# Per-row dequantisation factors and the deferred down-weight quantisation in the vector engine's tile schedule of the gated FFN

A Trainium2 kernel in raw Bass, reviewed for correctness before it was run.

## The reference

~~~python
import numpy as np
import jax
import jax.numpy as jnp
def _softmax(x, axis=-1):
    return jax.nn.softmax(x, axis=axis)
def _gelu(x):
    return jax.nn.gelu(x, approximate=True)
def _silu(x):
    return jax.nn.silu(x)
def _sigmoid(x):
    return jax.nn.sigmoid(x)
def _layernorm(x, axis=-1, eps=1e-05):
    m = jnp.mean(x, axis=axis, keepdims=True)
    v = jnp.var(x, axis=axis, keepdims=True)
    return (x - m) / jnp.sqrt(v + eps)
def _scatter_add(tgt, idx, src, axis=0):
    return tgt.at[idx].add(src)
def _segment_sum(src, seg, n):
    return jax.ops.segment_sum(src, seg, n)
kernel_name = 'mk_cond_seq_d1_seqx_r4_5a38b0'
def setup_inputs(seed: int=0):
    np.random.seed(seed)
    _w = jnp.asarray
    def _rec_inputs():
        import jax
        import jax.numpy as jnp
        _rk = jax.random.key(seed)
        x = -0.0003929 + 0.9999 * jax.random.normal(jax.random.fold_in(_rk, 1), (16, 256, 256), jnp.float32)
        _lenS = 256 - jax.random.randint(jax.random.fold_in(_rk, 7), (16,), 0, max(1, 256 // 4) + 1, jnp.int32)
        _lenS2 = 256 - jax.random.randint(jax.random.fold_in(_rk, 8), (16,), 0, max(1, 256 // 4) + 1, jnp.int32)
        cond_256 = -0.0209273 + 1.04763 * jax.random.normal(jax.random.fold_in(_rk, 11), (16, 64), jnp.float32)
        return (x, cond_256)
    x, cond_256 = _rec_inputs()
    def _L0_cond_setup():
        import jax, jax.numpy as jnp
        import numpy as np
        EPS = 1e-06
        def act_quant(x):
            scale = 127.0 / jnp.clip(jnp.max(jnp.abs(x), axis=-1, keepdims=True), 1e-05, None)
            return jnp.clip(jnp.round(x * scale), -128.0, 127.0) / scale
        def weight_quant(w):
            scale = 1.0 / jnp.clip(jnp.mean(jnp.abs(w)), 1e-05, None)
            return jnp.clip(jnp.round(w * scale), -1.0, 1.0) / scale
        key = jax.random.key(seed)
        k0, k1, k2, k3, k4 = jax.random.split(key, 5)
        B, S, D, FF, C = (4, 1024, 256, 1024, 64)
        return {'x': jax.random.normal(k0, (B, S, D), jnp.float32), 'cond': jax.random.normal(k1, (B, C), jnp.float32), 'norm_w': jax.random.normal(k2, (D, C), jnp.float32) * 0.02, 'up_w': jax.random.normal(k3, (2 * FF, D), jnp.float32) * 0.02, 'down_w': jax.random.normal(k4, (D, FF), jnp.float32) * 0.02}
    _L0_cond_all = _L0_cond_setup()
    _L0_cond_in = {k: v for k, v in _L0_cond_all.items() if k in ('norm_w', 'up_w', 'down_w')}
    del _L0_cond_all
    return {'x': x, 'cond_256': cond_256, 'L0_cond_norm_w': _L0_cond_in['norm_w'], 'L0_cond_up_w': _L0_cond_in['up_w'], 'L0_cond_down_w': _L0_cond_in['down_w']}
def reference(x, cond_256, L0_cond_norm_w, L0_cond_up_w, L0_cond_down_w):
    import jax
    import jax.numpy as jnp
    def _L0_cond_ref(x, cond, norm_w, up_w, down_w):
        import jax, jax.numpy as jnp
        import numpy as np
        EPS = 1e-06
        def act_quant(x):
            scale = 127.0 / jnp.clip(jnp.max(jnp.abs(x), axis=-1, keepdims=True), 1e-05, None)
            return jnp.clip(jnp.round(x * scale), -128.0, 127.0) / scale
        def weight_quant(w):
            scale = 1.0 / jnp.clip(jnp.mean(jnp.abs(w)), 1e-05, None)
            return jnp.clip(jnp.round(w * scale), -1.0, 1.0) / scale
        scale = cond @ norm_w.T + 1.0
        ms = jnp.mean(x * x, axis=-1, keepdims=True)
        h = x * (scale[:, None, :] * jax.lax.rsqrt(ms + EPS))
        u = h @ up_w.T
        val, gate = jnp.split(u, 2, axis=-1)
        h = val * jax.nn.gelu(gate, approximate=False)
        hq = h + jax.lax.stop_gradient(act_quant(h) - h)
        wq = down_w + jax.lax.stop_gradient(weight_quant(down_w) - down_w)
        y = hq @ wq.T
        return y + x
    x = _L0_cond_ref(x, cond_256, L0_cond_norm_w, L0_cond_up_w, L0_cond_down_w)
    return x
_drawn_inputs = setup_inputs
def setup_inputs(seed=0):
    import zlib
    import numpy as np
    out = dict(_drawn_inputs(seed))
    spreads = {}
    factors = {'cond_256': 8.0, 'L0_cond_norm_w': 8.0}
    for name, (base, spread) in spreads.items():
        noise = np.random.default_rng([zlib.crc32(name.encode()), seed]).standard_normal(out[name].shape)
        drawn = base * np.exp(spread * noise) if base else spread * noise
        out[name] = jnp.asarray(drawn.astype(out[name].dtype))
    for name, factor in factors.items():
        out[name] = (out[name] * factor).astype(out[name].dtype)
    return out
~~~

## The kernel before

This version read memory that it had not written, or went out of bounds:

~~~text
RuntimeError: Attempt to read data for sbuf tensor down_factor (id: 42) accessed memory that's uninitialized
~~~

~~~python
from contextlib import ExitStack
import concourse.bass as bass
from concourse import mybir
P = 128
F32 = mybir.dt.float32
F32R = mybir.dt.float32r
BF16 = mybir.dt.bfloat16
I32 = mybir.dt.int32
ALU = mybir.AluOpType
ACT = mybir.ActivationFunctionType
AX = mybir.AxisListType
EPS = 1e-6
CLIP = 1e-5
QMAX = 127.0
ROUND = 1.5 * 2.0 ** 23
RSQRT_SEED = float(0x5F3759DF)
RSQRT_STEPS = 4
def gated_ffn(nc, x_rows, x_cols, cond_t, norm_t, up_t, down_t, out_rows):
    bodies, _, K, body_tokens = x_cols.shape
    batches, _, per_batch, D = x_rows.shape
    C = cond_t.shape[0]
    UP_BLOCKS, BLOCK = up_t.shape[1], up_t.shape[3]
    HALVES = UP_BLOCKS // 2
    FF = HALVES * BLOCK
    FCH = FF // P
    TILES = body_tokens // P
    ROWS = TILES // per_batch
    TOK = per_batch * P
    assert K * P == D and FCH * P == FF and bodies * ROWS == batches
    with ExitStack() as ctx:
        def sb(name, shape, dt):
            return ctx.enter_context(nc.sbuf_tensor(name, shape, dt))
        def psum(name, shape, dt):
            return ctx.enter_context(nc.psum_tensor(name, shape, dt))
        def sem(name):
            return ctx.enter_context(nc.semaphore(name))
        x_sb = sb("x_sb", [P, batches, per_batch, D], F32)
        xt_sb = sb("xt_sb", [P, bodies, K, body_tokens], F32)
        up_sb = sb("up_sb", [P, UP_BLOCKS, K, BLOCK], F32)
        down_sb = sb("down_sb", [P, FCH, D], F32)
        cond_sb = sb("cond_sb", [C, batches], F32)
        norm_sb = sb("norm_sb", [C, K, P], F32)
        up_hi = sb("up_hi", [P, UP_BLOCKS, K, BLOCK], F32R)
        up_lo = sb("up_lo", [P, UP_BLOCKS, K, BLOCK], F32R)
        xs_hi = sb("xs_hi", [P, ROWS, K, TOK], F32R)
        xs_lo = sb("xs_lo", [P, ROWS, K, TOK], F32R)
        down_round = sb("down_round", [P, FCH, D], F32)
        down_abs = sb("down_abs", [P, FCH, D], F32)
        down_q = sb("down_q", [P, FCH, D], BF16)
        h_q = sb("h_q", [P, 2, FCH, P], BF16)
        gelu = sb("gelu", [P, HALVES, BLOCK], F32)
        h = sb("h", [P, 2, FF + 1], F32)
        h_round = sb("h_round", [P, 2, FF], F32)
        h_int = sb("h_int", [P, 2, FF], BF16)
        scale_sb = sb("scale_sb", [P, K, batches], F32)
        ones = sb("ones", [P, P], F32)
        round_bias = sb("round_bias", [P, 1], F32)
        square = sb("square", [P, TILES, D], F32)
        sumsq = sb("sumsq", [P, TILES], F32)
        ms = sb("ms", [P, TILES], F32)
        rs = sb("rs", [P, TILES], F32)
        rs_quant = sb("rs_quant", [P, TILES], F32)
        rs_next = sb("rs_next", [P, TILES], F32)
        newton = sb("newton", [P, TILES], F32)
        absmax = sb("absmax", [P, 1], F32)
        rowmax = sb("rowmax", [P, 1], F32)
        inverse = sb("inverse", [P, 1], F32)
        quant = sb("quant", [P, 2], F32)
        dequant = sb("dequant", [P, 2], F32)
        down_sum = sb("down_sum", [P, 1], F32)
        down_mean = sb("down_mean", [P, 1], F32)
        down_scale = sb("down_scale", [P, 1], F32)
        down_factor = sb("down_factor", [P, 1], F32)
        gate_ps = [psum(f"gate_ps{c}", [P, BLOCK], F32) for c in range(HALVES)]
        val_ps = [psum(f"val_ps{c}", [P, BLOCK], F32) for c in range(HALVES)]
        setup_ps = psum("setup_ps", [P, 512], F32)
        y_ps = [psum(f"y_ps{n}", [P, 512], F32) for n in range(2)]
        cond_loaded = sem("cond_loaded")
        up_loaded = [sem(f"up_loaded{n}") for n in range(UP_BLOCKS)]
        down_loaded = sem("down_loaded")
        xt_loaded = sem("xt_loaded")
        x_loaded = sem("x_loaded")
        stored = sem("stored")
        sp_passed = sem("sp_passed")
        pool_passed = sem("pool_passed")
        ones_ready = sem("ones_ready")
        bias_ready = sem("bias_ready")
        scale_ps_ready = sem("scale_ps_ready")
        scale_ready = sem("scale_ready")
        up_hi_ready = sem("up_hi_ready")
        up_lo_ready = sem("up_lo_ready")
        down_sum_ready = sem("down_sum_ready")
        down_sum_ps_ready = sem("down_sum_ps_ready")
        down_step = sem("down_step")
        down_q_ready = sem("down_q_ready")
        sumsq_ready = sem("sumsq_ready")
        newton_step = sem("newton_step")
        ms_ready = sem("ms_ready")
        rs_ready = sem("rs_ready")
        xs_hi_ready = sem("xs_hi_ready")
        xs_ready = sem("xs_ready")
        gate_ready = sem("gate_ready")
        val_ready = sem("val_ready")
        gelu_ready = sem("gelu_ready")
        h_ready = sem("h_ready")
        absmax_ready = sem("absmax_ready")
        rowmax_ready = sem("rowmax_ready")
        inverse_ready = sem("inverse_ready")
        quant_ready = sem("quant_ready")
        dequant_ready = sem("dequant_ready")
        round_ready = sem("round_ready")
        h_int_ready = sem("h_int_ready")
        turned = sem("turned")
        y_ready = sem("y_ready")
        y_done = sem("y_done")
        block = ctx.enter_context(nc.Block())
        def wait_alone(engine, semaphore, value, passed):
            engine.wait_ge(semaphore, value)
            engine.sem_inc(passed, 1)
        @block.sync
        def _(sp):
            def load_body(i):
                sp.dma_start(xt_sb[:, bass.ds(i, 1), :, :].rearrange("p o k t -> p (o k t)"),
                             x_cols[bass.ds(i, 1)].rearrange("o p k t -> p (o k t)"))\
                    .then_inc(xt_loaded, 16)
                sp.dma_start(x_sb[:, bass.ds(i * ROWS, ROWS), :, :],
                             x_rows[bass.ds(i * ROWS, ROWS)].rearrange("b p j d -> p b j d"))\
                    .then_inc(x_loaded, 16)
            def store_row(b):
                sp.wait_ge(y_done, (b + 1) * per_batch)
                sp.dma_start(out_rows[bass.ds(b, 1)].rearrange("o p j d -> (o p) (j d)"),
                             x_sb[:, bass.ds(b, 1), :, :].rearrange("p o j d -> p (o j d)")).then_inc(stored, 16)
            def turn(t, slot, reused):
                if reused:
                    wait_alone(sp, y_ready, t - 1, sp_passed)
                wait_alone(sp, h_int_ready, t + 1, sp_passed)
                sp.dma_start_transpose(h_q[:, slot, :, :], h_int[:, slot, :]).then_inc(turned, 16)
            def body(i, first, last):
                if not last:
                    sp.wait_ge(xt_loaded, 16 * (i + 1))
                    sp.wait_ge(x_loaded, 16 * (i + 1))
                    load_body(i + 1)
                for j in range(TILES):
                    turn(i * TILES + j, j % 2, not (first and j < 2))
                    if j % per_batch == 1 and not (first and j == 1):
                        store_row(i * ROWS + j // per_batch - 1)
            sp.dma_start(cond_sb[:, :], cond_t).then_inc(cond_loaded, 16)
            sp.dma_start(norm_sb[:, :, :], norm_t).then_inc(cond_loaded, 16)
            sp.dma_start(up_sb[:, 0, :, :], up_t[:, 0, :, :]).then_inc(up_loaded[0], 16)
            load_body(0)
            for n in range(1, UP_BLOCKS):
                sp.dma_start(up_sb[:, n, :, :], up_t[:, n, :, :]).then_inc(up_loaded[n], 16)
            sp.dma_start(down_sb[:, :, :], down_t).then_inc(down_loaded, 16)
            body(0, True, False)
            with sp.Fori(1, bodies - 1) as i:
                body(i, False, False)
            body(bodies - 1, False, True)
            store_row(batches - 1)
            sp.wait_ge(stored, 16 * batches)
        @block.gpsimd
        def _(pool):
            def rsqrt(i):
                v, y = ms[:, :], rs_next[:, :]
                steps = 1 + 4 * RSQRT_STEPS
                pool_wait(sumsq_ready, (i + 1) * TILES)
                nc.gpsimd.tensor_scalar(v, sumsq[:, :], 1.0 / D, EPS, ALU.mult, ALU.add).then_inc(ms_ready, 1)
                pool_wait(ms_ready, i + 1)
                nc.gpsimd.tensor_scalar(y.bitcast(I32), v.bitcast(I32), -0.5, RSQRT_SEED, ALU.mult, ALU.add)\
                    .then_inc(newton_step, 1)
                for n in range(RSQRT_STEPS):
                    at = i * steps + 4 * n
                    pool_wait(newton_step, at + 1)
                    nc.gpsimd.tensor_tensor(newton[:, :], y, y, ALU.mult).then_inc(newton_step, 1)
                    pool_wait(newton_step, at + 2)
                    nc.gpsimd.tensor_tensor(newton[:, :], newton[:, :], v, ALU.mult).then_inc(newton_step, 1)
                    pool_wait(newton_step, at + 3)
                    nc.gpsimd.tensor_scalar(newton[:, :], newton[:, :], -0.5, 1.5, ALU.mult, ALU.add)\
                        .then_inc(newton_step, 1)
                    pool_wait(newton_step, at + 4)
                    nc.gpsimd.tensor_tensor(y, newton[:, :], y, ALU.mult).then_inc(newton_step, 1)
                pool_wait(newton_step, (i + 1) * steps)
            def use_rs(tiles):
                nc.gpsimd.tensor_scalar(rs_quant[:, tiles], rs_next[:, tiles], QMAX, None, ALU.mult)\
                    .then_inc(rs_ready, 1)
                nc.gpsimd.tensor_copy(rs[:, tiles], rs_next[:, tiles]).then_inc(rs_ready, 1)
            def pool_wait(semaphore, value):
                wait_alone(pool, semaphore, value, pool_passed)
            nc.gpsimd.memset(ones[:, :], 1.0).then_inc(ones_ready, 1)
            nc.gpsimd.memset(round_bias[:, :], ROUND).then_inc(bias_ready, 1)
            rsqrt(0)
            use_rs(slice(0, TILES - 1))
            use_rs(slice(TILES - 1, TILES))
            with pool.Fori(1, bodies) as i:
                rsqrt(i)
                pool_wait(quant_ready, i * TILES - 1)
                use_rs(slice(0, TILES - 1))
                pool_wait(quant_ready, i * TILES)
                use_rs(slice(TILES - 1, TILES))
        @block.tensor
        def _(pe):
            def parts(b_slot, j):
                tokens = slice((j % per_batch) * P, (j % per_batch + 1) * P)
                for k in range(K):
                    yield k, xs_hi[:, b_slot, k, tokens], up_hi
                    yield k, xs_hi[:, b_slot, k, tokens], up_lo
                    yield k, xs_lo[:, b_slot, k, tokens], up_hi
            def up_product(out, j, n, done):
                every = list(parts(j // per_batch, j))
                for m, (k, x_part, up_part) in enumerate(every):
                    mm = nc.tensor.matmul(out[:, :], x_part, up_part[:, n, k, :],
                                          start=(m == 0), stop=(m == len(every) - 1))
                mm.then_inc(done, 1)
            def gate_half(i, j, c, first):
                t = i * TILES + j
                if first and j == 0:
                    pe.wait_ge(up_hi_ready, 2 * c + 1)
                    pe.wait_ge(up_lo_ready, 2 * c + 1)
                else:
                    pe.wait_ge(gelu_ready, HALVES * (t - 1) + c + 1)
                up_product(gate_ps[c], j, 2 * c, gate_ready)
            def val_half(i, j, c, first):
                t = i * TILES + j
                if first and j == 0:
                    pe.wait_ge(up_hi_ready, 2 * c + 2)
                    pe.wait_ge(up_lo_ready, 2 * c + 2)
                else:
                    pe.wait_ge(h_ready, HALVES * (t - 1) + c + 1)
                up_product(val_ps[c], j, 2 * c + 1, val_ready)
            def down_product(t, slot, reused):
                pe.wait_ge(turned, 16 * (t + 1))
                if reused:
                    pe.wait_ge(y_done, t - 1)
                for n in range(FCH):
                    mm = nc.tensor.matmul(y_ps[slot][:, 0:D], h_q[:, slot, n, :], down_q[:, n, :],
                                          start=(n == 0), stop=(n == FCH - 1))
                mm.then_inc(y_ready, 1)
            def body(i, first):
                for j in range(TILES):
                    t = i * TILES + j
                    if j % per_batch == 0:
                        pe.wait_ge(xs_ready, i * ROWS + j // per_batch + 1)
                    gate_half(i, j, 0, first)
                    val_half(i, j, 0, first)
                    if first and j == 1:
                        pe.wait_ge(ones_ready, 1)
                        pe.wait_ge(down_sum_ready, 1)
                        nc.tensor.matmul(setup_ps[:, 0:1], ones[:, :], down_sum[:, :], start=True, stop=True)\
                            .then_inc(down_sum_ps_ready, 1)
                    if not (first and j < 2):
                        if first and j == 2:
                            pe.wait_ge(down_q_ready, 1)
                        down_product(t - 2, j % 2, not (first and j < 4))
                    gate_half(i, j, 1, first)
                    val_half(i, j, 1, first)
            pe.wait_ge(cond_loaded, 32)
            for k in range(K):
                mm = nc.tensor.matmul(setup_ps[:, k * batches:(k + 1) * batches], norm_sb[:, k, :], cond_sb[:, :],
                                      start=True, stop=True)
            mm.then_inc(scale_ps_ready, 1)
            body(0, True)
            with pe.Fori(1, bodies) as i:
                body(i, False)
            for t in (bodies * TILES - 2, bodies * TILES - 1):
                down_product(t, t % 2, True)
        @block.scalar
        def _(act):
            def sum_of_squares(i, j):
                row = x_sb[:, bass.ds(i * ROWS + j // per_batch, 1), j % per_batch, :]\
                    .rearrange("p o d -> p (o d)")
                nc.scalar.activation(square[:, j, :], row, ACT.Square,
                                     accum_out=sumsq[:, j:j + 1]).then_inc(sumsq_ready, 1)
            def gelu_half(i, j, c, first):
                t = i * TILES + j
                act.wait_ge(gate_ready, HALVES * t + c + 1)
                if c == 0 and j in (0, TILES - 1):
                    act.wait_ge(rs_ready, 4 * i + (2 if j == 0 else 4))
                if not (first and j == 0):
                    act.wait_ge(h_ready, HALVES * (t - 1) + c + 1)
                nc.scalar.activation(gelu[:, c, :], gate_ps[c][:, :], ACT.Gelu,
                                     scale=rs[:, j:j + 1]).then_inc(gelu_ready, 1)
            def round_rows(t, slot, reused):
                act.wait_ge(quant_ready, t + 1)
                if reused:
                    act.wait_ge(h_int_ready, t - 1)
                nc.scalar.activation(h_round[:, slot, :], h[:, slot, 0:FF], ACT.Identity,
                                     scale=quant[:, slot:slot + 1], bias=round_bias[:, :])\
                    .then_inc(round_ready, 1)
            def body(i, first, last):
                for j in range(TILES):
                    t = i * TILES + j
                    if j == 0 and not last:
                        act.wait_ge(x_loaded, 16 * (i + 2))
                        act.wait_ge(ms_ready, i + 1)
                    gelu_half(i, j, 0, first)
                    if not (first and j == 0):
                        round_rows(t - 1, (j - 1) % 2, not (first and j < 3))
                    if j < TILES // 2 and not last:
                        sum_of_squares(i + 1, 2 * j)
                        sum_of_squares(i + 1, 2 * j + 1)
                    gelu_half(i, j, 1, first)
            act.wait_ge(x_loaded, 16)
            for j in range(TILES):
                sum_of_squares(0, j)
            for n in range(UP_BLOCKS):
                act.wait_ge(up_loaded[n], 16)
                nc.scalar.activation(up_hi[:, n, :, :], up_sb[:, n, :, :], ACT.Copy).then_inc(up_hi_ready, 1)
            act.wait_ge(down_loaded, 16)
            nc.scalar.activation(down_abs[:, :, :], down_sb[:, :, :], ACT.Abs, accum_out=down_sum[:, :])\
                .then_inc(down_sum_ready, 1)
            act.wait_ge(bias_ready, 1)
            body(0, True, False)
            with act.Fori(1, bodies - 1) as i:
                body(i, False, False)
            body(bodies - 1, False, True)
            last = bodies * TILES - 1
            round_rows(last, last % 2, True)
        @block.vector
        def _(dve):
            def scaled_parts(i, row, reused):
                b = i * ROWS + row
                if row == 0:
                    dve.wait_ge(xt_loaded, 16 * (i + 1))
                if reused:
                    dve.wait_ge(val_ready, (b - ROWS + 1) * per_batch * HALVES)
                tokens = slice(row * TOK, (row + 1) * TOK)
                for k in range(K):
                    xt = xt_sb[:, bass.ds(i, 1), k, tokens].rearrange("p o t -> p (o t)")
                    nc.vector.tensor_scalar(xs_hi[:, row, k, :], xt, scale_sb[:, k, bass.ds(b, 1)], None, ALU.mult)\
                        .then_inc(xs_hi_ready, 1)
                for k in range(K):
                    xt = xt_sb[:, bass.ds(i, 1), k, tokens].rearrange("p o t -> p (o t)")
                    dve.wait_ge(xs_hi_ready, b * K + k + 1)
                    ins = nc.vector.scalar_tensor_tensor(xs_lo[:, row, k, :], xt, scale_sb[:, k, bass.ds(b, 1)],
                                                         xs_hi[:, row, k, :].bitcast(F32), ALU.mult, ALU.subtract)
                ins.then_inc(xs_ready, 1)
            def h_half(i, j, c, first):
                t = i * TILES + j
                slot = j % 2
                columns = slice(c * BLOCK, (c + 1) * BLOCK)
                dve.wait_ge(val_ready, HALVES * t + c + 1)
                dve.wait_ge(gelu_ready, HALVES * t + c + 1)
                if c == 0 and not (first and j < 2):
                    dve.wait_ge(round_ready, t - 1)
                nc.vector.tensor_tensor(h[:, slot, columns], val_ps[c][:, :], gelu[:, c, :], ALU.mult)\
                    .then_inc(h_ready, 1)
                dve.wait_ge(h_ready, HALVES * t + c + 1)
                if c == 0:
                    nc.vector.tensor_reduce(h[:, slot, FF:FF + 1], h[:, slot, columns], AX.X, ALU.max,
                                            apply_absolute_value=True).then_inc(absmax_ready, 1)
                else:
                    dve.wait_ge(absmax_ready, HALVES * t + 1)
                    nc.vector.tensor_reduce(absmax[:, :], h[:, slot, BLOCK:FF + 1], AX.X, ALU.max,
                                            apply_absolute_value=True).then_inc(absmax_ready, 1)
            def row_factors(i, j):
                t = i * TILES + j
                slot = j % 2
                dve.wait_ge(absmax_ready, HALVES * (t + 1))
                nc.vector.tensor_scalar(rowmax[:, :], absmax[:, :], rs[:, j:j + 1], CLIP, ALU.mult, ALU.max)\
                    .then_inc(rowmax_ready, 1)
                if j in (0, TILES - 1):
                    dve.wait_ge(rs_ready, 4 * i + (2 if j == 0 else 4))
                dve.wait_ge(rowmax_ready, t + 1)
                nc.vector.reciprocal(inverse[:, :], rowmax[:, :]).then_inc(inverse_ready, 1)
                dve.wait_ge(inverse_ready, t + 1)
                nc.vector.tensor_tensor(quant[:, slot:slot + 1], rs_quant[:, j:j + 1], inverse[:, :], ALU.mult)\
                    .then_inc(quant_ready, 1)
                nc.vector.tensor_scalar(dequant[:, slot:slot + 1], rowmax[:, :], down_factor[:, :], None,
                                        ALU.mult).then_inc(dequant_ready, 1)
            def integers(t, slot, reused):
                dve.wait_ge(round_ready, t + 1)
                if reused:
                    dve.wait_ge(turned, 16 * (t - 1))
                nc.vector.tensor_scalar(h_int[:, slot, :], h_round[:, slot, :], -ROUND, None, ALU.add)\
                    .then_inc(h_int_ready, 1)
            def result(i, j):
                t = i * TILES + j
                row = x_sb[:, bass.ds(i * ROWS + j // per_batch, 1), j % per_batch, :]\
                    .rearrange("p o d -> p (o d)")
                dve.wait_ge(y_ready, t + 1)
                dve.wait_ge(dequant_ready, t + 1)
                nc.vector.scalar_tensor_tensor(row, y_ps[j % 2][:, 0:D], dequant[:, j % 2:j % 2 + 1], row,
                                               ALU.mult, ALU.add).then_inc(y_done, 1)
            def body(i, first, last):
                for j in range(TILES):
                    t = i * TILES + j
                    h_half(i, j, 0, first)
                    if not (first and j == 0):
                        integers(t - 1, (j - 1) % 2, not (first and j < 3))
                    if not (first and j < 2):
                        result(*((i, j - 2) if j >= 2 else (i - 1, j + 2)))
                    if j == 0:
                        scaled_parts(i, 1, not first)
                    if j == per_batch and not last:
                        scaled_parts(i + 1, 0, True)
                    h_half(i, j, 1, first)
                    if first and j == 1:
                        down_weights()
                    row_factors(i, j)
            def down_weights():
                dve.wait_ge(down_sum_ps_ready, 1)
                nc.vector.tensor_scalar(down_mean[:, :], setup_ps[:, 0:1], 1.0 / (FF * D), CLIP, ALU.mult, ALU.max)\
                    .then_inc(down_step, 1)
                dve.wait_ge(down_step, 1)
                nc.vector.tensor_scalar(down_factor[:, :], down_mean[:, :], 1.0 / QMAX, None, ALU.mult)\
                    .then_inc(down_step, 1)
                nc.vector.reciprocal(down_scale[:, :], down_mean[:, :]).then_inc(down_step, 1)
                dve.wait_ge(down_step, 3)
                dve.wait_ge(down_sum_ready, 1)
                nc.vector.tensor_scalar(down_round[:, :, :], down_sb[:, :, :], down_scale[:, :], 1.0,
                                        ALU.mult, ALU.min).then_inc(down_step, 1)
                dve.wait_ge(down_step, 4)
                nc.vector.tensor_scalar(down_round[:, :, :], down_round[:, :, :], -1.0, ROUND,
                                        ALU.max, ALU.add).then_inc(down_step, 1)
                dve.wait_ge(down_step, 5)
                nc.vector.tensor_scalar(down_q[:, :, :], down_round[:, :, :], -ROUND, None, ALU.add)\
                    .then_inc(down_q_ready, 1)
            dve.wait_ge(scale_ps_ready, 1)
            nc.vector.tensor_scalar(scale_sb[:, :, :].rearrange("p k b -> p (k b)"), setup_ps[:, 0:K * batches],
                                    1.0, None, ALU.add).then_inc(scale_ready, 1)
            dve.wait_ge(scale_ready, 1)
            scaled_parts(0, 0, False)
            for n in range(UP_BLOCKS):
                dve.wait_ge(up_hi_ready, n + 1)
                nc.vector.tensor_tensor(up_lo[:, n, :, :], up_sb[:, n, :, :], up_hi[:, n, :, :].bitcast(F32),
                                        ALU.subtract).then_inc(up_lo_ready, 1)
            body(0, True, False)
            with dve.Fori(1, bodies - 1) as i:
                body(i, False, False)
            body(bodies - 1, False, True)
            last = bodies * TILES - 1
            integers(last, last % 2, True)
            result(bodies - 1, TILES - 2)
            result(bodies - 1, TILES - 1)
def kernel(x, cond_256, L0_cond_norm_w, L0_cond_up_w, L0_cond_down_w):
    import numpy as np
    import concourse.bacc as bacc
    from concourse.bass_utils import run_bass_kernel_spmd
    x, cond, norm_w, up_w, down_w = (np.asarray(a) for a in (x, cond_256, L0_cond_norm_w, L0_cond_up_w,
                                                             L0_cond_down_w))
    batches, seq, d = x.shape
    ff = down_w.shape[1]
    per_batch, k, half, body_rows = seq // P, d // P, ff // 2, 2
    x_rows = x.reshape(batches, P, per_batch, d)
    x_cols = x_rows.reshape(batches // body_rows, body_rows, P, per_batch, k, P).transpose(0, 5, 4, 1, 3, 2)
    x_cols = x_cols.reshape(batches // body_rows, P, k, body_rows * seq)
    up_t = up_w.reshape(2, 2, half, k, P)[::-1].transpose(4, 1, 0, 3, 2).reshape(P, 4, k, half)
    down_t = down_w.reshape(d, ff // P, P).transpose(2, 1, 0)
    norm_t = norm_w.reshape(k, P, -1).transpose(2, 0, 1)
    arrays = {"x_rows": x_rows, "x_cols": x_cols, "cond_t": cond.T, "norm_t": norm_t, "up_t": up_t,
              "down_t": down_t}
    arrays = {name: np.ascontiguousarray(a) for name, a in arrays.items()}
    nc = bacc.Bacc("TRN2", target_bir_lowering=False, num_devices=1)
    args = [nc.dram_tensor(name, a.shape, mybir.dt.from_np(a.dtype), kind="ExternalInput").ap()
            for name, a in arrays.items()]
    out = nc.dram_tensor("y_rows", x_rows.shape, F32, kind="ExternalOutput").ap()
    gated_ffn(nc, *args, out)
    r = run_bass_kernel_spmd(nc, [arrays], core_ids=[0])
    return r.results[0]["y_rows"].reshape(batches, seq, d)
~~~

## The change

The down-weight quantisation runs inside the first body, so the up projection can start before it. The dequantisation factor of a tile needs `down_factor`, so it moves out of `row_factors` into `row_results`, one tile later, after `down_weights()` has run. `rowmax` gets two slots, and a tile's row maximum stays in its slot until then. After the last body, a trailing `row_results` call serves the final tile.

~~~diff
--- before.py
+++ after.py
@@ -62,9 +62,9 @@
         rs_quant = sb("rs_quant", [P, TILES], F32)
         rs_next = sb("rs_next", [P, TILES], F32)
         newton = sb("newton", [P, TILES], F32)
         absmax = sb("absmax", [P, 1], F32)
-        rowmax = sb("rowmax", [P, 1], F32)
+        rowmax = sb("rowmax", [P, 2], F32)
         inverse = sb("inverse", [P, 1], F32)
         quant = sb("quant", [P, 2], F32)
         dequant = sb("dequant", [P, 2], F32)
         down_sum = sb("down_sum", [P, 1], F32)
@@ -354,19 +354,20 @@
             def row_factors(i, j):
                 t = i * TILES + j
                 slot = j % 2
                 dve.wait_ge(absmax_ready, HALVES * (t + 1))
-                nc.vector.tensor_scalar(rowmax[:, :], absmax[:, :], rs[:, j:j + 1], CLIP, ALU.mult, ALU.max)\
+                nc.vector.tensor_scalar(rowmax[:, slot:slot + 1], absmax[:, :], rs[:, j:j + 1], CLIP, ALU.mult, ALU.max)\
                     .then_inc(rowmax_ready, 1)
                 if j in (0, TILES - 1):
                     dve.wait_ge(rs_ready, 4 * i + (2 if j == 0 else 4))
                 dve.wait_ge(rowmax_ready, t + 1)
-                nc.vector.reciprocal(inverse[:, :], rowmax[:, :]).then_inc(inverse_ready, 1)
+                nc.vector.reciprocal(inverse[:, :], rowmax[:, slot:slot + 1]).then_inc(inverse_ready, 1)
                 dve.wait_ge(inverse_ready, t + 1)
                 nc.vector.tensor_tensor(quant[:, slot:slot + 1], rs_quant[:, j:j + 1], inverse[:, :], ALU.mult)\
                     .then_inc(quant_ready, 1)
-                nc.vector.tensor_scalar(dequant[:, slot:slot + 1], rowmax[:, :], down_factor[:, :], None,
-                                        ALU.mult).then_inc(dequant_ready, 1)
+            def row_results(t, slot):
+                nc.vector.tensor_scalar(dequant[:, slot:slot + 1], rowmax[:, slot:slot + 1], down_factor[:, :],
+                                        None, ALU.mult).then_inc(dequant_ready, 1)
             def integers(t, slot, reused):
                 dve.wait_ge(round_ready, t + 1)
                 if reused:
                     dve.wait_ge(turned, 16 * (t - 1))
@@ -385,17 +386,18 @@
                     t = i * TILES + j
                     h_half(i, j, 0, first)
                     if not (first and j == 0):
                         integers(t - 1, (j - 1) % 2, not (first and j < 3))
+                        if first and j == 1:
+                            down_weights()
+                        row_results(t - 1, (j - 1) % 2)
                     if not (first and j < 2):
                         result(*((i, j - 2) if j >= 2 else (i - 1, j + 2)))
                     if j == 0:
                         scaled_parts(i, 1, not first)
                     if j == per_batch and not last:
                         scaled_parts(i + 1, 0, True)
                     h_half(i, j, 1, first)
-                    if first and j == 1:
-                        down_weights()
                     row_factors(i, j)
             def down_weights():
                 dve.wait_ge(down_sum_ps_ready, 1)
                 nc.vector.tensor_scalar(down_mean[:, :], setup_ps[:, 0:1], 1.0 / (FF * D), CLIP, ALU.mult, ALU.max)\
@@ -428,8 +430,9 @@
                 body(i, False, False)
             body(bodies - 1, False, True)
             last = bodies * TILES - 1
             integers(last, last % 2, True)
+            row_results(last, last % 2)
             result(bodies - 1, TILES - 2)
             result(bodies - 1, TILES - 1)
 def kernel(x, cond_256, L0_cond_norm_w, L0_cond_up_w, L0_cond_down_w):
     import numpy as np
~~~

## The check

The check is the build for the chip, then a run in the instruction-level simulator with its race detector on. The run must end, and the outputs must be finite and agree with the reference within bounds. The ways it can end:

A. it passes
B. a data race: two accesses to the same memory (SBUF, PSUM or DRAM) that nothing orders, a PSUM bank conflict among them
C. a semaphore race: a wait that different increments can meet, or an increment or clear that is not ordered with a wait and can change what the wait sees
D. deadlock or hang: instructions wait on each other for ever, whether the build finds the cycle, the simulator stops, or the run times out
E. NaN or inf turns up in an output or on the way
F. wrong values: finite, but they differ from the reference by more than the check allows
G. a read of memory that was never written or still holds another tile's data, or an access out of bounds
H. the build refuses the kernel: no space, an operand or instruction that the hardware rules do not allow, or a check of the builder such as low-precision accumulation
I. the chip stops the program with an error

## The review, before the run

Sizes: 8 bodies, TILES = 4, 32 tiles t, HALVES = 2, K = 2, FCH = 8.

**The earlier fault.** `down_factor` is written in `down_weights()`, called at `if first and j == 1`, directly before `row_results(0, 0)`. DVE passes `dve.wait_ge(down_step, 3)` before any later read. No read of `down_factor` comes earlier, since `row_factors` no longer uses it.

**Deadlock from moving `down_weights`.** It waits for `down_sum_ps_ready`. PE raises that at j == 1 after `val_half(0,1,0)`, which needs `h_ready >= 1`, and after `down_sum_ready`, which ACT raises before its body. DVE gave `h_ready` 1 in tile 0. PE's next work, `gate_half(0,1,1)`, needs `gelu_ready >= 2`, also from tile 0. `down_product(0)` waits for `down_q_ready` at j == 2, which DVE raises in tile 1. There is no cycle.

**`rowmax`.** Tile t writes slot t%2. `reciprocal` reads it after `rowmax_ready >= t+1`, and `row_results(t)` reads it in tile t+1. The next write of that slot is in tile t+2, after `result(t)` waited `dequant_ready >= t+1`. Safe.

**`dequant`.** `row_results(t)` writes slot t%2 in tile t+1; the previous reader, `result(t-2)`, ran in tile t. Between them DVE waits on its own later `h_ready >= 2t+2`, so the in-order engine has finished that read. The adjacent `result(t-1)` uses the other slot. At j == 0, `(j - 1) % 2` is 1 and t-1 is odd, which agrees.

**Counts.** `dequant_ready` gets one increment per tile: 31 in the bodies (none in the first tile) and one from the trailing `row_results(last, ...)`. `result(30)` needs 31 and `result(31)` needs 32.

**`quant`, `inverse`, `absmax`.** `integers(t-1)` waits `round_ready >= t`, which implies `quant(t-1)` is done before `inverse` is rewritten. `h_half` waits `round_ready >= t-1` before `h` and later `quant` are reused.

**`rs`, `rs_quant`.** Pool waits `quant_ready` 4i-1 and then 4i before overwriting. Every reader of those columns precedes that `quant`. The `rowmax` read of `rs` comes before DVE's own `rs_ready` wait, but ACT waited on `rs_ready` before the gelu that DVE awaited.

**PSUM.** Seven banks are used. `gate_ps` is guarded by `gelu_ready`, `val_ps` by `h_ready`, and `y_ps` by `y_done >= t-1`. The reuse of `setup_ps` comes after `xs_ready`, hence after the scale read.

**Transposes.** `h_q` reuse waits `y_ready >= t-1`; `h_int` reuse waits `turned >= 16(t-1)`. All transposes go out from SP, so there is one transposing stream.

**Least trusted place: `turned`.** `turn(t+1)` needs `h_int_ready >= t+2` and `y_ready >= t`. Neither proves that `turn(t)` has landed, so two transposes may share the semaphore while PE waits for `16 * (t + 1)`. The Trainium skill's DMA page warns against two in-flight DMAs on one semaphore. Here they sit on one queue roughly a tile apart, and the simulated order should be the intended one. The detector could still object. The change does not touch this.

**Tail.** `integers(31)` leads to `turn(31)` and `down_product(31)`, which needs `y_done >= 30` from `result(29)` in tile 31. `store_row(15)` needs `y_done` 32, and 32 results are issued.

**Layout and numerics.** `up_t` orders blocks gate, val per half. `x_cols` and `x_rows` agree on token 2p+j. The weight is clipped before rounding, which is equivalent because the limits are integers. `quant` = 127·rs/rowmax and `dequant` = rowmax·mean/127 reproduce the reference. Integers up to 127 are exact in bf16. The transposed layout `[p, n, token]` matches `down_t`, provided the DMA transpose splits rows as n·128+p.

**Space.** About 182 KiB of SBUF per partition is used, and the change adds 4 bytes.

A 0.72, B 0.05, C 0.09, D 0.03, E 0.01, F 0.05, G 0.02, H 0.02, I 0.01

Forecast: A

## The result

The version failed with a semaphore race.

~~~text
SemaphoreRace: SP (I-70) increments semaphore 138:turned from 16 to 32 and is not ordered after PE (I-478)'s wait for it >= 16, which can be met by SP (I-67) (incremented it to 16) and also by this update: on hardware the wait may pass after either.
~~~

## The repair

A later version passed the same check. Against the failing version:

~~~diff
--- before.py
+++ after.py
@@ -110,16 +110,25 @@
         dequant_ready = sem("dequant_ready")
         round_ready = sem("round_ready")
         h_int_ready = sem("h_int_ready")
-        turned = sem("turned")
+        turned = [sem(f"turned{n}") for n in range(2)]
         y_ready = sem("y_ready")
         y_done = sem("y_done")
         block = ctx.enter_context(nc.Block())
         def wait_alone(engine, semaphore, value, passed):
             engine.wait_ge(semaphore, value)
             engine.sem_inc(passed, 1)
+        def of_slot(i, j):
+            return i * (TILES // 2) + j // 2
+        def before(i, j):
+            return (i, j - 1) if j >= 1 else (i - 1, j - 1 + TILES)
+        def two_before(i, j):
+            return before(*before(i, j))
         @block.sync
         def _(sp):
-            def load_body(i):
+            def load_body(i, other_loads):
+                if other_loads:
+                    sp.wait_ge(xt_loaded, 16 * i)
+                    sp.wait_ge(x_loaded, 16 * i)
                 sp.dma_start(xt_sb[:, bass.ds(i, 1), :, :].rearrange("p o k t -> p (o k t)"),
                              x_cols[bass.ds(i, 1)].rearrange("o p k t -> p (o k t)"))\
                     .then_inc(xt_loaded, 16)
@@ -134,12 +143,10 @@
                 if reused:
                     wait_alone(sp, y_ready, t - 1, sp_passed)
                 wait_alone(sp, h_int_ready, t + 1, sp_passed)
-                sp.dma_start_transpose(h_q[:, slot, :, :], h_int[:, slot, :]).then_inc(turned, 16)
-            def body(i, first, last):
-                if not last:
-                    sp.wait_ge(xt_loaded, 16 * (i + 1))
-                    sp.wait_ge(x_loaded, 16 * (i + 1))
-                    load_body(i + 1)
+                sp.dma_start_transpose(h_q[:, slot, :, :], h_int[:, slot, :]).then_inc(turned[slot], 16)
+            def body(i, first, load):
+                if load:
+                    load_body(i + 2, True)
                 for j in range(TILES):
                     turn(i * TILES + j, j % 2, not (first and j < 2))
                     if j % per_batch == 1 and not (first and j == 1):
@@ -147,14 +154,16 @@
             sp.dma_start(cond_sb[:, :], cond_t).then_inc(cond_loaded, 16)
             sp.dma_start(norm_sb[:, :, :], norm_t).then_inc(cond_loaded, 16)
             sp.dma_start(up_sb[:, 0, :, :], up_t[:, 0, :, :]).then_inc(up_loaded[0], 16)
-            load_body(0)
+            load_body(0, False)
             for n in range(1, UP_BLOCKS):
                 sp.dma_start(up_sb[:, n, :, :], up_t[:, n, :, :]).then_inc(up_loaded[n], 16)
             sp.dma_start(down_sb[:, :, :], down_t).then_inc(down_loaded, 16)
-            body(0, True, False)
-            with sp.Fori(1, bodies - 1) as i:
-                body(i, False, False)
-            body(bodies - 1, False, True)
+            load_body(1, True)
+            body(0, True, True)
+            with sp.Fori(1, bodies - 2) as i:
+                body(i, False, True)
+            body(bodies - 2, False, False)
+            body(bodies - 1, False, False)
             store_row(batches - 1)
             sp.wait_ge(stored, 16 * batches)
         @block.gpsimd
@@ -226,8 +235,9 @@
                 else:
                     pe.wait_ge(h_ready, HALVES * (t - 1) + c + 1)
                 up_product(val_ps[c], j, 2 * c + 1, val_ready)
-            def down_product(t, slot, reused):
-                pe.wait_ge(turned, 16 * (t + 1))
+            def down_product(i, j, reused):
+                t, slot = i * TILES + j, j % 2
+                pe.wait_ge(turned[slot], 16 * (of_slot(i, j) + 1))
                 if reused:
                     pe.wait_ge(y_done, t - 1)
                 for n in range(FCH):
@@ -249,7 +259,7 @@
                     if not (first and j < 2):
                         if first and j == 2:
                             pe.wait_ge(down_q_ready, 1)
-                        down_product(t - 2, j % 2, not (first and j < 4))
+                        down_product(*two_before(i, j), not (first and j < 4))
                     gate_half(i, j, 1, first)
                     val_half(i, j, 1, first)
             pe.wait_ge(cond_loaded, 32)
@@ -260,8 +270,8 @@
             body(0, True)
             with pe.Fori(1, bodies) as i:
                 body(i, False)
-            for t in (bodies * TILES - 2, bodies * TILES - 1):
-                down_product(t, t % 2, True)
+            down_product(bodies - 1, TILES - 2, True)
+            down_product(bodies - 1, TILES - 1, True)
         @block.scalar
         def _(act):
             def sum_of_squares(i, j):
@@ -367,10 +377,11 @@
             def row_results(t, slot):
                 nc.vector.tensor_scalar(dequant[:, slot:slot + 1], rowmax[:, slot:slot + 1], down_factor[:, :],
                                         None, ALU.mult).then_inc(dequant_ready, 1)
-            def integers(t, slot, reused):
+            def integers(i, j, reused):
+                t, slot = i * TILES + j, j % 2
                 dve.wait_ge(round_ready, t + 1)
                 if reused:
-                    dve.wait_ge(turned, 16 * (t - 1))
+                    dve.wait_ge(turned[slot], 16 * of_slot(i, j))
                 nc.vector.tensor_scalar(h_int[:, slot, :], h_round[:, slot, :], -ROUND, None, ALU.add)\
                     .then_inc(h_int_ready, 1)
             def result(i, j):
@@ -386,12 +397,12 @@
                     t = i * TILES + j
                     h_half(i, j, 0, first)
                     if not (first and j == 0):
-                        integers(t - 1, (j - 1) % 2, not (first and j < 3))
+                        integers(*before(i, j), not (first and j < 3))
                         if first and j == 1:
                             down_weights()
                         row_results(t - 1, (j - 1) % 2)
                     if not (first and j < 2):
-                        result(*((i, j - 2) if j >= 2 else (i - 1, j + 2)))
+                        result(*two_before(i, j))
                     if j == 0:
                         scaled_parts(i, 1, not first)
                     if j == per_batch and not last:
@@ -430,7 +441,7 @@
                 body(i, False, False)
             body(bodies - 1, False, True)
             last = bodies * TILES - 1
-            integers(last, last % 2, True)
+            integers(bodies - 1, TILES - 1, True)
             row_results(last, last % 2)
             result(bodies - 1, TILES - 2)
             result(bodies - 1, TILES - 1)
~~~

## Which parts matter

Each of these was run through the same check:

- the repair without its part at lines 154 to 230 (from `body(0, True, False)`) of the failing version: was refused by the build ("IndexError: For AP AP { tensor: Py(0x7f17d1920ae0), offset: Int(0), ap: BoxedI64Pairs([[8192, 128], [1024, 8], [512, 2], [1, 512]]), const_val: None, runtime_checks: RuntimeChecks(None), dep_tracking_offset: None }, index DynSlice(start=9, size=1, step=1), with start_max=9, for dimension 1 is out of range [0, 8). This range may be overly conservative - you can refine it with nc.s_assert_within/ge/le() /   line 126, in gated_ffn: @block.sync /   line 164, in _: body(bodies - 1, False, True)")
- the repair without its part at lines 252 to 264 (from `down_product(t - 2, j % 2, not (first and j < 4))`) of the failing version: deadlocked ("DeadlockException: Deadlock detected! / simulate(): machine quiescent with 40 timeline(s) still parked — deadlock: /   core 0 I-1154: parked on SemWait { wait: SyncWait { sync_type: semaphore, id: 140, ant_name: Some("y_ready"), wait_mode: sem_ge_imm, wait_value: Some(2), wait_reg: None }, receive_overhead_ns: 11 }")
- the repair without its part at lines 394 to 433 (from `result(*((i, j - 2) if j >= 2 else (i - 1, j + 2)))`) of the failing version: deadlocked ("DeadlockException: Deadlock detected! / simulate(): machine quiescent with 5 timeline(s) still parked — deadlock: /   core 0 I-1553: parked on SemWait { wait: SyncWait { sync_type: semaphore, id: 136, ant_name: Some("round_ready"), wait_mode: sem_ge_imm, wait_value: Some(126), wait_reg: None }, receive_overhead_ns: 11 }")

## Why

**The fault.** One semaphore counts the transposes of both slots. SP issues `sp.dma_start_transpose(h_q[:, slot, :, :], h_int[:, slot, :]).then_inc(turned, 16)`, and PE waits with `pe.wait_ge(turned, 16 * (t + 1))`. Nothing makes SP hold the next transpose until the previous one has landed or been awaited.

**The message, counted out.** PE's only wait for 16 is `down_product` with t = 0, in the first body at j == 2. The increment to 16 is `turn` with t = 0, and the one from 16 to 32 is `turn` with t = 1.

In the first body, `turn(1)` is not `reused`, so it waits only for `h_int_ready` 2. DVE raises that in `integers(1)`, at j == 2, after `h_half(0, 2, 0)`. That half needs `val_ready` 5, which PE raises in `val_half(0, 2, 0)`, just above `down_product(0)`.

So `turn(1)` is ordered after PE's val product but not after PE's wait. `integers(1)` does not wait on `turned` either, because `reused` is false. Both transposes may be in flight, and the wait for 16 can be met by a mixture of their increments.

Later tiles have the same shape. `turn(t+1)` needs `y_ready` t, which covers only `down_product(t-1)`. DVE's wait `dve.wait_ge(turned, 16 * (t - 1))` is exposed too: it is meant for `turn(t-2)`, while `turn(t-1)` may already be running.

The change to `row_results` did not create this. The earlier version read `down_factor` in tile 0, before `integers(1)` could release the second transpose.

**What removes it.** The repair uses `turned = [sem(f"turned{n}") for n in range(2)]`, with the increment on `turned[slot]` and both waits counted by `of_slot`, which equals t // 2.

On one semaphore, `turn(t)` is now followed by `turn(t+2)`. That one waits for `y_ready` t+1, so for `down_product(t)` and hence for PE's wait. It also waits for `h_int_ready` t+3, raised by `integers(t+2)` after DVE's wait for `turn(t)`. Both waits are ordered before the next increment, so this cures the race and does not merely silence the check.

**What the part runs decide.** They show mismatched halves of the edit, not separate causes.

- **Lines 154 to 230.** The old call `body(bodies - 1, False, True)` now means "load", so it asks for body 9 of 8, and the build refuses.
- **Lines 252 to 264.** The old arguments of `down_product` are read as (i, j). At t = 3 this gives i = 1, j = 1, and PE waits for `turned[1]` 48. In code order SP has issued `turn(1)` and stands in `turn(3)` before its transpose, waiting for `y_ready` 2. PE stands in the j == 3 call, before the matmuls that would raise `y_ready` to 2. PE needs more slot-1 transposes, and SP needs PE's product. DVE's `result(0, 1)` also waits for `y_ready` 2; the message does not name the engine.
- **Lines 394 to 433.** The old `result` arguments equal `two_before`, so that line is neutral. The old tail `integers(last, last % 2, True)` becomes i = 31, j = 1, so t = 125 and a wait for `round_ready` 126, of which there are 32. In code order ACT's last `round_rows` has already given its increment, so DVE waits for increments that no code makes.

**Not settled.** The earlier loading (`load_body(i + 2, True)`) keeps the old guard, a wait for all earlier loads, and does not bear on `turned`. The repair without the whole loading change was not run. A single semaphore with `sp.wait_ge(turned, 16 * t)` before each transpose might also pass, since the loads use that form and passed; not run.

## On a chip

Yes, it could do harm: by the Trainium skill's page "DMA: Bandwidth & Descriptors", early engine completions of a second DMA can fill the count of the first, and stale reads were observed on trn2 that way. Here PE could multiply a partly written `h_q` slot, or DVE could overwrite `h_int` while it is still being read. The code releases successive transposes one tile apart, and no run shows how often it would strike.

## The review in hindsight

The review found the cause and chose another letter. It named `turned` as the least trusted place and derived that `h_int_ready >= t+2` and `y_ready >= t` do not prove that `turn(t)` has landed. It even cited the warning about two DMAs on one semaphore.

The step that went wrong is "they sit on one queue roughly a tile apart, and the simulated order should be the intended one". That takes likely timing for ordering, although the check has a race detector. One queue does not order completions on the skill's DMA page.

"The change does not touch this" was also used as reassurance. The earlier version failed on the `down_factor` read in tile 0, and the second transpose comes only after `integers(1)` at j == 2, so that run had cleared nothing about `turned`.

Finishing the trace for t = 0 would have settled it. `turn(1)` has no `reused` wait, and the last PE work it depends on, `val_half(0, 2, 0)`, stands before PE's wait for 16 in the code.

## What to carry to other kernels

For each wait on a DMA semaphore, ask whether the next increment can be issued before that wait has passed and without its issuer having waited for the counted increments; distance in time or a shared queue does not answer this. With two buffers in flight, give each slot its own semaphore and show that the next DMA on that semaphore is ordered after every wait for the earlier count, or after the increments that those waits count. When a change cures an early failure, review the untouched code behind that point as though it had never been checked. When a helper's arguments change meaning, convert every call, loop tails included: old calls here ended in deadlock or a refused build.
